# A change to a kernel

A Trainium2 kernel in Tile. Each change is traced through the code before it is run; then its result is given, and at the end why.

## The inputs

From the reference program:

~~~python
kernel_name = 'mk_decoder_preln_d2_seqx_r8_9a8519'
~~~

The reference program's inputs, by name, type and shape:

~~~text
x: float32 [16, 256, 128]
ctx_1024: float32 [16, 64, 128]
L0_attn_Wq: float32 [128, 1024]
L0_attn_Wk: float32 [128, 1024]
L0_attn_Wv: float32 [128, 1024]
L0_attn_Wo: float32 [1024, 128]
L0_attn_bo: float32 [128]
L0_xattn_W_lin: float32 [256, 128]
L0_xattn_b_lin: float32 [128]
L0_xattn_W_gate: float32 [256, 128]
L0_xattn_b_gate: float32 [128]
L0_ffn_ln_gamma: float32 [128]
L0_ffn_ln_beta: float32 [128]
L0_ffn_router_w: float32 [128, 8]
L0_ffn_gate_up_w: float32 [8, 128, 1024]
L0_ffn_down_w: float32 [8, 512, 128]
L0_ffn_shared_gate_up_w: float32 [128, 256]
L0_ffn_shared_down_w: float32 [128, 128]
L1_attn_qkv_w: float32 [384, 128]
L1_attn_qkv_b: float32 [384]
L1_attn_out_w: float32 [128, 128]
L1_attn_out_b: float32 [128]
L1_xattn_w_q: float32 [128, 128]
L1_xattn_w_kv: float32 [256, 128]
L1_xattn_w_out: float32 [128, 128]
L1_xattn_b_out: float32 [128]
L1_ffn_gate_w: float32 [128, 8]
L1_ffn_wg: float32 [8, 128, 64]
L1_ffn_wu: float32 [8, 128, 64]
L1_ffn_wd: float32 [8, 64, 128]
L1_ffn_sg: float32 [128, 128]
L1_ffn_su: float32 [128, 128]
L1_ffn_sd: float32 [128, 128]
~~~

## The kernel

This version passes the check below. Parts that the changes do not touch are left out, as marked.

~~~python
import math
from contextlib import ExitStack
import concourse.bass as bass
import concourse.tile as tile
from concourse import mybir
from concourse.masks import make_identity
from concourse._compat import with_exitstack
F32 = mybir.dt.float32
I32 = mybir.dt.int32
AF = mybir.ActivationFunctionType
ALU = mybir.AluOpType
AX = mybir.AxisListType
PSUM = bass.MemoryType.PSUM
P = 128
B, N, D = 16, 256, 128
S = 64
T = B * N
CH = 512
NCHUNK = T // CH
TPC = CH // P
H = 16
E = 8
NT = T // P
NTILE = 2 * NT + E - 1
EARLY_C = 6
EARLY = -(-(2 * CH * EARLY_C - E * (P - 1)) // P)
LATE = NTILE - EARLY
# ... lines 28 to 33 stand in the diff
    for i in range(n + max(lags)):
        for stage, lag in zip(stages, lags):
# ... lines 36 to 39 left out
    for piece in background:
        piece()
@with_exitstack
def kernel_body(ctx: ExitStack, tc: tile.TileContext, a: dict, out: bass.AP):
# ... lines 44 to 47 left out
    small = ctx.enter_context(tc.tile_pool(name="small", bufs=4))
    def load(pool, shape, src, tag, queue=None):
        t = pool.tile(list(shape), F32, tag=tag, name=tag)
        (queue or nc.sync).dma_start(t, src)
        return t
    def row_of(src):
        return src.rearrange("(o d) -> o d", o=1).partition_broadcast(P)
# ... lines 55 to 57 left out
    def load_x(c):
        nc.sync.dma_start(
# ... lines 60 to 67 stand in the diff
    nc.vector.memset(ones, 1.0)
    nhalf = const.tile([P, TPC], F32, tag="nhalf", name="nhalf")
# ... lines 70 to 72 left out
    def layernorm_stats(src, tag):
# ... lines 74 to 84 left out
    def normalise(dst, src, tag):
        mv, rstd = layernorm_stats(src, tag)
        for t in range(TPC):
            nc.vector.tensor_scalar(
                dst[:, t, :], src[:, t, :], mv[:, t, 0:1], rstd[:, t : t + 1],
                ALU.subtract, ALU.mult,
            )
# ... lines 92 to 98 stand in the diff
            xn = work.tile([P, TPC, D], F32, tag="xn", name=f"xn_{tag}")
        normalise(xn, x[c], tag)
# ... lines 101 to 107 stand in the diff
            return small.tile(list(shape), F32, tag=f"r{nt}_{what}", name=f"{what}_{tag}", bufs=2)
        def first_max(src, k, dst):
            m = new(f"m{k}", (P, nt))
            nc.vector.tensor_reduce(m, src, AX.X, ALU.max)
            eq = new(f"eq{k}")
            nc.vector.tensor_tensor(eq, src, bc(m), ALU.is_equal)
# ... lines 114 to 120 stand in the diff
            return m, dst
        m1, oh1 = first_max(lg, 1, out1)
        yield None
        rest = new("rest")
        nc.vector.scalar_tensor_tensor(rest, oh1, -BIG, lg, ALU.mult, ALU.add)
        m2, oh2 = first_max(rest, 2, out2)
        dm = new("dm", (P, nt))
        nc.vector.tensor_tensor(dm, m2, m1, ALU.subtract)
        yield oh1, oh2, dm
    def shares(dm, w1, w2, e2):
        nc.scalar.activation(e2, dm, AF.Exp)
        nc.vector.tensor_scalar(w1, e2, 1.0, None, ALU.add)
        nc.vector.reciprocal(w1, w1)
        nc.vector.tensor_tensor(w2, e2, w1, ALU.mult)
    def route(lg, tag):
        oh1, oh2, dm = list(choice(lg, TPC, tag))[-1]
        def new(what):
            return small.tile([P, TPC], F32, tag=f"r_{what}", name=f"{what}_{tag}", bufs=2)
        w1, w2, e2 = new("w1"), new("w2"), new("e2")
# ... lines 140 to 147 left out
    def logits_of(psum_pool, ptag, srcT, rw, tag):
# ... lines 149 to 153 left out
        lg = small.tile([P, TPC, E], F32, tag="r_lg", name=f"lgs_{tag}", bufs=2)
        nc.vector.tensor_copy(lg, pl)
        return lg
    def weights_T(dst, psum_pool, ptag, comb, tag):
        pc = psum_pool.tile([E, CH], F32, tag=ptag, name=f"cT_{tag}")
        for t in range(TPC):
# ... lines 160 to 169 stand in the diff
    with ExitStack() as ph:
        DH = 64
        NPAIR = H // 2
        apool = ph.enter_context(tc.tile_pool(name="w_a0", bufs=1))
        wq = load(apool, [P, H * DH], a["L0_attn_Wq"], "wq", nc.scalar)
        wk = load(apool, [P, H * DH], a["L0_attn_Wk"], "wk", nc.scalar)
        bob = load(apool, [P, D], row_of(a["L0_attn_bo"]), "bob")
# ... lines 177 to 193 left out
        bet = load(wpool, [P, 1], a["L0_ffn_ln_beta"].rearrange("(d o) -> d o", o=1), "bet")
        rw0 = load(wpool, [P, E], a["L0_ffn_router_w"], "rw0")
        sgu0 = load(wpool, [P, 2 * P], a["L0_ffn_shared_gate_up_w"], "sgu0")
        sdn0 = load(wpool, [P, D], a["L0_ffn_shared_down_w"], "sdn0")
        for c in range(2, NCHUNK):
            load_x(c)
# ... lines 200 to 218 stand in the diff
            "dn0",
        )
        strip = apool.tile([P, H, 2 * P], F32, tag="strip", name="strip0")
        def bias_strips():
            disti, dist = strip[:, H - 1, :].bitcast(I32), strip[:, H - 2, :]
            nc.gpsimd.iota(disti, [[-1, 2 * P]], base=P, channel_multiplier=1)
            nc.vector.tensor_copy(dist, disti)
            base = (2.0**8) ** (1.0 / H)
            for h in (*range(H - 2), H - 1, H - 2):
# ... lines 228 to 230 left out
                nc.gpsimd.affine_select(
                    strip[:, h, :], strip[:, h, :], [[-1, 2 * P]], ALU.is_ge, BIG,
                    base=P, channel_multiplier=1,
                )
        xtp = ph.enter_context(tc.tile_pool(name="xt_a0", bufs=2))
        qkvp = ph.enter_context(tc.tile_pool(name="qkv_a0", bufs=2))
        pp = ph.enter_context(tc.tile_pool(name="p_a0", bufs=8))
        ps_s = ph.enter_context(tc.tile_pool(name="ps_s0", bufs=4, space=PSUM))
        ps_m = ph.enter_context(tc.tile_pool(name="ps_m0", bufs=3, space=PSUM))
# ... lines 240 to 242 left out
        def stats(c, t0, what="a0"):
            if t0 == 0:
                lnv[what, c] = small.tile(
                    [P, TPC, 2], F32, tag=f"ln_mv_{what}", name=f"mv_{what}_{c}", bufs=2
                )
            for t in (t0, t0 + 1):
                st = small.tile([P, 6], F32, tag="ln_st0", name=f"st_{what}_{c}_{t}")
                nc.vector.bn_stats(st, x[c][:, t, :])
                nc.vector.bn_aggr(lnv[what, c][:, t, :], st)
        def root(c, what, scale=1.0, shift=LN_EPS):
# ... lines 253 to 257 left out
        def centred(c, what, dst, engine):
            mv, rstd = lnv[what, c], lnv["r", what, c]
            for t in range(TPC):
                engine.tensor_scalar(
                    dst[:, t, :], x[c][:, t, :], mv[:, t, 0:1], rstd[:, t : t + 1],
                    ALU.subtract, ALU.mult,
                )
        def shifted(c, what, dst):
            mv, rstd = lnv[what, c], lnv["r", what, c]
            nb = small.tile([P, TPC], F32, tag="nb", name=f"nb_{what}_{c}", bufs=2)
# ... lines 268 to 274 stand in the diff
            root(c, "a0")
            lnv[c] = work.tile([P, TPC, D], F32, tag="xn", name=f"xn_a0_{c}")
            centred(c, "a0", lnv[c], engine or nc.gpsimd)
        def biased(c):
            nc.gpsimd.tensor_tensor(
                x[c], x[c], bob.unsqueeze(1).to_broadcast([P, TPC, D]), ALU.add
# ... lines 281 to 385 left out
        def values(u):
# ... lines 387 to 389 left out
            for jt, c0 in ((0, 0), (1, P)):
                for h in (2 * pair, 2 * pair + 1):
                    rows = slice((h % 2) * DH, (h % 2 + 1) * DH)
# ... lines 393 to 405 left out
        ctxT = wpool.tile([P, B * S], F32, tag="ctxT", name="ctxT")
        half_of = wpool.tile([P, 2], F32, tag="half_of", name="half_of")
        before = wpool.tile([P, P], F32, tag="before", name="before")
        first = wpool.tile([P, E], F32, tag="first", name="first")
        chosen = fp.tile([P, 2, NT, E], F32, tag="chosen", name="chosen")
        slot = fp.tile([P, 2, NT], F32, tag="slot", name="slot")
        slot_in = fp.tile([P, 2, NT], I32, tag="slot_in", name="slot_in")
# ... lines 413 to 419 stand in the diff
        tab_b = fp.tile([1, 2, LATE], I32, tag="tab_b", name="tab_b")
        puts, tabled, room = [], {}, {"m": ps_m}
        def front_constants():
            nc.gpsimd.affine_select(
                half_of, ones[:, 0:2], [[-S, 2]], ALU.is_ge, 0.0, base=0, channel_multiplier=1
            )
            nc.gpsimd.affine_select(
                half_of, half_of, [[S, 2]], ALU.is_ge, 0.0, base=S - 1, channel_multiplier=-1
            )
            nc.gpsimd.affine_select(
                before, ones[:, 0:P], [[1, P]], ALU.is_ge, 0.0, base=-1, channel_multiplier=-1
            )
            for dst, step, base in ((first, T, 0), (rev, -1, E)):
# ... lines 433 to 445 stand in the diff
                ALU.is_ge, 0.0, base=-1, channel_multiplier=0,
            )
# ... lines 448 to 460 left out
        def front_pieces(c):
            seqs = (2 * c, 2 * c + 1)
            t0 = c * TPC
            g = {}
            def held(what, shape, bufs=1):
                g[what] = fp.tile(list(shape), F32, tag=what, name=f"{what}_{c}", bufs=bufs)
                return g[what]
# ... lines 468 to 528 left out
                nc.vector.tensor_tensor(g["ex"], g["ex"], g.pop("sp"), ALU.mult)
# ... lines 530 to 562 left out
                    x[c], g["xn"], 0.5, x[c], ALU.mult, ALU.add
                )
# ... lines 565 to 571 stand in the diff
                held("xT", (P, CH))
                nc.scalar.activation(g["xT"], g.pop("tp"), AF.Identity, bias=bet, scale=gam)
# ... lines 574 to 578 left out
                    )
            def p_logits():
# ... lines 581 to 587 stand in the diff
            def p_second():
                oh1, oh2, dm = next(g["choice"])
                nc.vector.tensor_copy(gap[:, t0 : t0 + TPC], dm)
# ... lines 591 to 602 left out
            def p_pos():
                ts = slice(t0, t0 + TPC)
                row = held("row", (P, TPC, E))
# ... lines 606 to 608 left out
                for k in range(2):
                    at = held("at", (P, TPC, E), 2)
# ... lines 611 to 684 left out
        def new(what, shape):
            return fp.tile(list(shape), F32, tag=f"t_{what}", name=f"t_{what}")
        def mm_counts(tiles_seen):
            ps = tabled["ps"] = room["m"].tile(
                [P, E], F32, tag="m", name=f"counts_{tiles_seen}"
            )
            nc.tensor.matmul(ps, ones, seen[:, tiles_seen, :], start=True, stop=True)
        def tiles_of(what, less):
            cnt = new("cnt", (P, E))
            nc.vector.tensor_scalar(cnt, tabled.pop("ps"), -float(less), None, ALU.add)
# ... lines 695 to 699 left out
            nc.vector.tensor_reduce(num, big, AX.X, ALU.add)
        def starts_of(what, num):
            sq = new("sq", (P, E, E))
            nc.vector.tensor_tensor(
                sq, num.unsqueeze(1).to_broadcast([P, E, E]), lower, ALU.mult
            )
# ... lines 706 to 711 stand in the diff
            else:
                nc.vector.tensor_tensor(d, done[0:1, :], start[0:1, :], ALU.subtract)
                nc.vector.tensor_scalar(d, d, float(P), None, ALU.mult)
# ... lines 715 to 735 stand in the diff
            return row
        def early_pieces():
            def table():
                tiles_of("num_a", P - 1)
                starts_of("start_a", tabled["num_a"])
            def table2():
                start = tabled["start_a"]
                row = entries(tab_a, EARLY, start, None)
                nc.vector.tensor_copy(tab_a[:, 1, :], row)
                done = tabled["done"] = new("done", (P, E))
# ... lines 746 to 749 left out
        def late_pieces():
            def table():
                tiles_of("num_b", 0)
                left = new("left", (P, E))
                nc.vector.tensor_tensor(left, tabled["num_b"], tabled["done"], ALU.subtract)
                starts_of("start_b", left)
                tabled["left"] = left
            def table2():
                row = entries(tab_b, LATE, tabled["start_b"], tabled["done"])
# ... lines 759 to 811 stand in the diff
        with tc.manual_schedule(engines=ordered):
            for t0 in (0, 2):
                stats(0, t0)
            normed(0, nc.vector)
# ... lines 816 to 826 left out
            side = {}
            def plan(first, pieces):
                for k, piece in enumerate(pieces):
                    side.setdefault(first + k, []).append(piece)
# ... lines 831 to 839 left out
            for i in range(steps):
# ... lines 841 to 894 left out
                if at(1):
                    exponentials(at(1), 1)
                if at(5):
# ... lines 898 to 909 stand in the diff
            return (tab_a, i) if i < EARLY else (tab_b, i - EARLY)
        def fetch(i):
            tab, k = entry(i)
            r = nc.values_load(
# ... lines 914 to 920 stand in the diff
            tab, k = entry(i)
# ... lines 922 to 938 stand in the diff
                tab[0:1, 0, k : k + 1], engines=[mybir.EngineType.PE], min_val=0, max_val=E - 1
            )
            state[i]["e"] = e
            xT, gu = state[i].pop("xT"), state[i].pop("gu")
            for what, pool, lo in (("g", ps_g, 0), ("u", ps_u, F0)):
                ps = state[i][what] = pool.tile(
# ... lines 945 to 958 left out
        def down(i):
            s = state[i]
            ps = s["y"] = ps_m.tile([P, D], F32, tag="m", name=f"y0_{i}")
            for f in range(NF0):
                nc.tensor.matmul(
                    ps, s["hT"][:, f, :],
                    dn0[:, bass.ds(s["e"], 1), f, :].rearrange("p e d -> p (e d)"),
# ... lines 966 to 974 stand in the diff
                weights(i)
            for i in range(AHEAD):
# ... lines 977 to 979 left out
            for i in range(NTILE + 2):
# ... lines 981 to 992 left out
                if 0 <= i - 2 < NTILE:
                    down(i - 2)
                if i + 1 < NTILE:
                    turned(i + 1)
                if i < NTILE:
                    gated(i)
# ... lines 999 to 1135 stand in the diff
                st = small.tile([P, 6], F32, tag="ln_st0", name=f"st_a1_{b}_{t}")
                nc.vector.bn_stats(st, x[b // 2][:, b % 2 * 2 + t, :])
                nc.vector.bn_aggr(lnv[b][:, t, :], st)
        def normed(b, engine=None):
            mv = lnv.pop(b)
            ve = small.tile([P, 2], F32, tag="ln_ve1", name=f"ve_a1_{b}", bufs=2)
            nc.gpsimd.tensor_scalar(ve, mv[:, :, 1], LN_EPS, None, ALU.add)
            rstd = small.tile([P, 2], F32, tag="ln_rstd1", name=f"rstd_a1_{b}", bufs=2)
            nc.gpsimd.tensor_tensor(rstd, ve, nhalf[:, 0:2], ALU.pow)
            xn = lnv[b] = xtp.tile([P, 2, D], F32, tag="xn1", name=f"xn_a1_{b}")
            xs = x[b // 2][:, tiles_of(b), :]
            for t in range(2):
                (engine or nc.gpsimd).tensor_scalar(
                    xn[:, t, :], xs[:, t, :], mv[:, t, 0:1], rstd[:, t : t + 1],
# ... lines 1150 to 1156 stand in the diff
            xn = lnv.pop(b)
            for t in range(2):
                nc.tensor.transpose(ps[:, t * P : (t + 1) * P], xn[:, t, :], ident)
        def turned(b):
            xnT[b] = xtp.tile([P, N], F32, tag="xnT", name=f"xnT1_{b}")
            nc.scalar.copy(xnT[b], m_of.pop(("x", b)))
# ... lines 1163 to 1175 left out
        def qk_out(b, which, g0):
            ps = m_of.pop(("qk", b, which, g0))
            for u in range(2):
                dst = qk[b][which][:, g0 + u, :]
# ... lines 1180 to 1212 left out
                on[b] = qkvp.tile([P, 2, H, DH1], F32, tag="on", name=f"on1_{b}")
# ... lines 1214 to 1221 left out
            ps = m_of["on", b] = ps_m.tile([P, 2, P], F32, tag="m", name=f"onT1_{b}")
# ... lines 1223 to 1233 left out
        def y_out(b):
            xs = x[b // 2][:, (b % 2) * 2 : (b % 2) * 2 + 2, :]
# ... lines 1236 to 1238 left out
        def scores(u):
# ... lines 1240 to 1243 left out
            for it in range(2):
                for h, g, r in heads_of(s4):
                    rows = slice(r * 32, (r + 1) * 32)
# ... lines 1247 to 1250 left out
        def greatest(u, i):
            b, h = u[0], heads_of(u[1])[i][0]
            ps = ps_of.pop((b, h))
            pr = pr_of[b, h] = pp.tile([P, 2, N], F32, tag="pr", name=f"p1_{b}_{h}")
            nm = nm_of[b, h] = small.tile([P, 2], F32, tag="nm1", name=f"nm1_{b}_{h}", bufs=8)
# ... lines 1256 to 1262 stand in the diff
        def exponentials(u, i):
            b, h = u[0], heads_of(u[1])[i][0]
            pr, nm = pr_of[b, h], nm_of.pop((b, h))
            for it in range(2):
                nc.scalar.activation(
                    pr[:, it, :], pr[:, it, :], AF.Exp, bias=nm[:, it : it + 1], scale=-1.0
# ... lines 1269 to 1294 left out
        def values_out(u):
            b, s4 = u
            if s4 == 0:
                oa[b] = qkvp.tile([P, NQ, N], F32, tag="oa", name=f"oa1_{b}")
            nc.scalar.copy(oa[b][:, s4, :], o_of.pop((b, s4)))
        ordered = {
# ... lines 1301 to 1329 stand in the diff
                "pS pT0 dG0 pT1 dT0 dG1 pM0 aE0 aT1 aM0 dG3 pM1 dM0 dG2 dM1 pV aM1 pT2 pT3 aE1 aE2"
                " dT2 aT3 aV pM2 dM2 aM2 aE3 dX"
            )
            units = [(b, s4) for b in range(B) for s4 in range(NQ)]
            n = len(units)
            for i in range(n + 6):
                b, p = divmod(i, NQ)
                nxt, last = b + 1, b - 1
                def at(lag):
# ... lines 1339 to 1361 left out
                def piece(k, part):
# ... lines 1363 to 1368 left out
                parts = {
# ... lines 1370 to 1375 left out
                    "dM": lambda k: piece(k, 1),
                    "dX": lambda k: [what(b2) for what, b2 in ahead.get(i, [])],
                    "aE": lambda k: lagged(0, exponentials, k),
                    "aT": lambda k: lagged(1, flipped, k, nc.scalar.copy),
                    "aV": lambda k: lagged(2, values_out),
                    "aM": lambda k: piece(k, 2),
# ... lines 1382 to 1387 stand in the diff
        prp = ph.enter_context(tc.tile_pool(name="pr_l1", bufs=6))
        ptp = ph.enter_context(tc.tile_pool(name="pt_l1", bufs=2))
        hbp = ph.enter_context(tc.tile_pool(name="hb_l1", bufs=2))
        lnp = ph.enter_context(tc.tile_pool(name="ln_l1", bufs=4))
        ps_s = ph.enter_context(tc.tile_pool(name="ps_sl1", bufs=1, space=PSUM))
        ps_m = ph.enter_context(tc.tile_pool(name="ps_ml1", bufs=2, space=PSUM))
# ... lines 1394 to 1396 left out
        held = {}
# ... lines 1398 to 1400 left out
        def stats(what, c, half):
            if ("mv", what, c) not in held:
                held["mv", what, c] = lnp.tile(
                    [P, TPC, 2], F32, tag=f"mv_{what}", name=f"mv_{what}_{c}"
                )
            for t in (2 * half, 2 * half + 1):
                st = small.tile([P, 6], F32, tag="ln_st0", name=f"st_{what}_{c}_{t}")
                nc.vector.bn_stats(st, x[c][:, t, :])
                nc.vector.bn_aggr(held["mv", what, c][:, t, :], st)
# ... lines 1410 to 1417 left out
                nb = held["nb", c] = lnp.tile([P, TPC], F32, tag="nb", name=f"nb_{c}")
# ... lines 1419 to 1472 left out
            t = xtp.tile([P, H, S // 2], F32, tag="half", name=f"half_{u}")
# ... lines 1474 to 1480 left out
            nc.vector.tensor_reduce(sm, held.pop(("half", u))[:, :, 0 : S // 4], AX.X, ALU.add)
# ... lines 1482 to 1563 left out
            nc.vector.tensor_copy(lg, held.pop(("lg", c)))
# ... lines 1565 to 1675 left out
        PLAN = (
# ... lines 1677 to 1685 left out
        plan = [part.split(":") for part in PLAN.split()]
# ... lines 1687 to 1693 left out
_AS_THEY_ARE = [
# ... lines 1695 to 1705 left out
    got = {n: np.ascontiguousarray(inputs[n]) for n in _AS_THEY_ARE}
# ... lines 1707 to 1711 left out
    bias = np.asarray(inputs["L1_attn_qkv_b"]).reshape(16, 3, 8)
    w = [w[:, i].reshape(128, 128).T for i in range(3)]
    bias = [bias[:, i].reshape(1, 128) for i in range(3)]
# ... lines 1715 to 1740 left out
~~~

## The check

Each version is built for the chip and then run in the instruction-level simulator with its race detector on. The run must end, and the outputs must be finite and agree with the reference within bounds. A version can fail by a data race, a semaphore race, a deadlock, NaN or inf, wrong values, a read of memory that it has not written, or a refusal by the build. The simulator fills memory that was never written with NaN and refuses most reads of bytes that still belong to an earlier tile. Tile gives a tile its slot at its first write; tiles of one tag take their slots in the order in which the code first writes them, while other ready work may be reordered; a deadlock over slots is found when the kernel is built.

## Change 1, to the kernel above

~~~diff
--- before.py
+++ after.py
@@ -28,6 +28,8 @@
 ROWS = E * T + (E - 1) * P
 LN_EPS = 1e-5
 BIG = 1e30
+W = D + 2
+DUMP = 2 * T
 def pipelined(units, stages, lags, background=()):
     background = list(background)
     n = len(units)
@@ -60,8 +62,8 @@
             x[c], x_rows[c * CH : (c + 1) * CH, :].rearrange("(t p) d -> p t d", p=P)
         )
     load_x(0)
-    rows_in = tc.dram_tile([ROWS, D], F32, name="rows_in")
-    rows_out = tc.dram_tile([NTILE * P, D], F32, name="rows_out")
+    rows_in = tc.dram_tile([ROWS, W], F32, name="rows_in")
+    rows_out = tc.dram_tile([DUMP + 2 * P, D], F32, name="rows_out")
     ident = const.tile([P, P], F32, tag="ident", name="ident")
     make_identity(nc, ident)
     ones = const.tile([P, P], F32, tag="ones", name="ones")
@@ -92,7 +94,7 @@
     def transposed(psum_pool, ptag, src, tag):
         ps = psum_pool.tile([P, CH], F32, tag=ptag, name=f"tp_{tag}")
         for t in range(TPC):
-            nc.tensor.transpose(ps[:, t * P : (t + 1) * P], src[:, t, :], ident)
+            nc.tensor.transpose(ps[:, t * P : (t + 1) * P], src[:, t, 0:D], ident)
         return ps
     def normed_T(dst, psum_pool, ptag, c, tag, xn=None):
         if xn is None:
@@ -101,7 +103,7 @@
         nc.scalar.copy(dst, transposed(psum_pool, ptag, xn, tag))
     wpool = ctx.enter_context(tc.tile_pool(name="w_rest", bufs=1))
     rev = const.tile([P, E], F32, tag="rev", name="rev")
-    def choice(lg, nt, tag, out1=None, out2=None):
+    def choice(lg, nt, tag, out1=None, out2=None, best=None):
         def bc(t):
             return t.unsqueeze(2).to_broadcast([P, nt, E])
         def new(what, shape=(P, nt, E)):
@@ -114,7 +116,7 @@
             nc.vector.tensor_tensor(
                 eq, eq, rev.unsqueeze(1).to_broadcast([P, nt, E]), ALU.mult
             )
-            mi = new(f"mi{k}", (P, nt))
+            mi = new(f"mi{k}", (P, nt)) if k == 2 or best is None else best
             nc.vector.tensor_reduce(mi, eq, AX.X, ALU.max)
             dst = eq if dst is None else dst
             nc.vector.tensor_tensor(dst, eq, bc(mi), ALU.is_equal)
@@ -160,10 +162,9 @@
             nc.tensor.transpose(pc[:, t * P : (t + 1) * P], comb[:, t, :], ident)
         nc.vector.tensor_copy(dst, pc)
     slots = ctx.enter_context(tc.tile_pool(name="slots", bufs=1))
-    slot_out = slots.tile([P, 2, NT], I32, tag="slot_out", name="slot_out")
     weight = slots.tile([P, 2, NT], F32, tag="weight", name="weight")
     moe0 = ExitStack()
-    fp = moe0.enter_context(tc.tile_pool(name="front", bufs=1))
+    fp = moe0.enter_context(tc.tile_pool(name="front", bufs=1, side="right"))
     F0 = 512
     NF0 = F0 // P
     w0pool = moe0.enter_context(tc.tile_pool(name="w_f0", bufs=1, side="right"))
@@ -200,19 +201,20 @@
         wqk1 = load(wpool, [P, 2, 4, P], a["L1_attn_wqk"], "wqk1")
         wv1 = load(wpool, [P, D], a["L1_attn_wv"], "wv1")
         bqk1 = load(wpool, [P, 8], a["L1_attn_bqk"].rearrange("o w g p -> p (o w g)"), "bqk1")
-        bv1 = load(wpool, [1, D], a["L1_attn_bv"], "bv1")
         wo1 = wpool.tile([P, D], F32, tag="wo1", name="wo1")
         for s4 in range(4):
             for g in range(4):
                 at, h = (s4 * 4 + g) * 8, 4 * g + (g + s4) % 4
                 nc.sync.dma_start(wo1[at : at + 8, :], a["L1_attn_wo"][h * 8 : h * 8 + 8, :])
-        bo1 = load(wpool, [1, D], a["L1_attn_out_b"].rearrange("(o d) -> o d", o=1), "bo1")
-        zero = apool.tile([P, 2 * P], F32, tag="zero", name="zero")
+        zero = apool.tile([P, 2, W], F32, tag="zero", name="zero")
         nc.gpsimd.memset(zero, 0.0)
+        dump = apool.tile([P, 2], I32, tag="dump", name="dump")
+        nc.gpsimd.iota(dump, [[1, 2]], base=DUMP, channel_multiplier=2)
+        nc.gpsimd.tensor_copy(zero[:, :, D], dump)
         for r in range(0, ROWS, 2 * P):
             n = min(2 * P, ROWS - r)
             nc.sync.dma_start(
-                rows_in[r : r + n, :].rearrange("(p r) d -> p (r d)", p=P), zero[:, 0:n]
+                rows_in[r : r + n, :].rearrange("(p r) d -> p r d", p=P), zero[:, 0 : n // P, :]
             )
         dn0 = load(
             w0pool, [P, E, NF0, D], a["L0_ffn_down_w"].rearrange("e (c p) d -> p e c d", p=P),
@@ -268,7 +270,7 @@
             nc.vector.scalar_tensor_tensor(nb, mv[:, :, 0], -1.0, rstd, ALU.mult, ALU.mult)
             for t in range(TPC):
                 nc.scalar.activation(
-                    dst[:, t, :], x[c][:, t, :], AF.Identity, bias=nb[:, t : t + 1],
+                    dst[:, t, 0:D], x[c][:, t, :], AF.Identity, bias=nb[:, t : t + 1],
                     scale=rstd[:, t : t + 1],
                 )
         def normed(c, engine=None):
@@ -413,7 +415,9 @@
         seen = fp.tile([P, NT + 1, E], F32, tag="seen", name="seen")
         gap = fp.tile([P, NT], F32, tag="gap", name="gap")
         full = fp.tile([P, E, T // P], F32, tag="full", name="full")
-        tiles = fp.tile([1, EARLY, E], F32, tag="tiles", name="tiles")
+        tiles = fp.tile([P, EARLY, E], F32, tag="tiles", name="tiles")
+        twice = fp.tile([P, NT], F32, tag="twice", name="twice")
+        etab = fp.tile([P, NTILE], F32, tag="etab", name="etab")
         spare = fp.tile([1, LATE], F32, tag="spare", name="spare")
         lower = fp.tile([P, E, E], F32, tag="lower", name="lower")
         tab_a = fp.tile([1, 2, EARLY], I32, tag="tab_a", name="tab_a")
@@ -433,13 +437,14 @@
                 ti = small.tile([P, E], I32, tag="ints", name="ints")
                 nc.gpsimd.iota(ti, [[step, E]], base=base, channel_multiplier=0)
                 nc.gpsimd.tensor_copy(dst, ti)
-            for dst, pattern, base in (
-                (full, [[0, E], [P, T // P]], 0),
-                (tiles, [[1, EARLY], [0, E]], 0),
-                (spare, [[P, LATE]], E * T - (T * 2 // P - EARLY) * P),
+            for dst, pattern, base, each in (
+                (full, [[0, E], [P, T // P]], 0, 0),
+                (tiles, [[1, EARLY], [0, E]], 0, 0),
+                (twice, [[2 * P, NT]], 0, 2),
+                (spare, [[P, LATE]], E * T - (T * 2 // P - EARLY) * P, 0),
             ):
                 ti = fp.tile(list(dst.shape), I32, tag="ints", name="ints")
-                nc.gpsimd.iota(ti, pattern, base=base, channel_multiplier=0)
+                nc.gpsimd.iota(ti, pattern, base=base, channel_multiplier=each)
                 nc.gpsimd.tensor_copy(dst, ti)
             nc.gpsimd.affine_select(
                 lower, ones[:, 0 : E * E].rearrange("p (a b) -> p a b", a=E), [[1, E], [-1, E]],
@@ -565,7 +570,8 @@
             def p_root2():
                 root(c, "f0", 1.0 + LN_EPS, LN_EPS * LN_EPS)
             def p_centred2():
-                shifted(c, "f0", held("xn2", (P, TPC, D), 2))
+                shifted(c, "f0", held("xn2", (P, TPC, W), 2))
+                nc.vector.tensor_copy(g["xn2"][:, :, D], twice[:, t0 : t0 + TPC])
             def mm_turn2():
                 g["tp"] = transposed(room["m"], "m", g["xn2"], f"f0_{c}")
             def p_turned2():
@@ -581,7 +587,8 @@
                 nc.vector.tensor_copy(held("lg", (P, TPC, E)), g.pop("pl"))
                 ts = slice(t0, t0 + TPC)
                 g["choice"] = choice(
-                    g["lg"], TPC, f"f0_{c}", chosen[:, 0, ts, :], chosen[:, 1, ts, :]
+                    g["lg"], TPC, f"f0_{c}", chosen[:, 0, ts, :], chosen[:, 1, ts, :],
+                    g["xn2"][:, :, D + 1],
                 )
             def p_first():
                 next(g["choice"])
@@ -706,6 +713,7 @@
             start = tabled[what] = new(what, (P, E))
             nc.vector.tensor_reduce(start, sq, AX.X, ALU.add)
         def entries(tab, n, start, done):
+            at = slice(0, EARLY) if done is None else slice(EARLY, NTILE)
             d = new("d", (1, E))
             if done is None:
                 nc.vector.tensor_scalar(d, start[0:1, :], -float(P), None, ALU.mult)
@@ -715,21 +723,22 @@
             dd = new("dd", (1, E))
             nc.vector.tensor_copy(dd[:, 0:1], d[:, 0:1])
             nc.vector.tensor_tensor(dd[:, 1:E], d[:, 1:E], d[:, 0 : E - 1], ALU.subtract)
-            ge = new("ge", (1, EARLY, E))[:, 0:n, :]
+            ge = new("ge", (P, EARLY, E))[:, 0:n, :]
             nc.vector.tensor_tensor(
-                ge, tiles[:, 0:n, :], start[0:1, :].unsqueeze(1).to_broadcast([1, n, E]),
-                ALU.is_ge,
-            )
-            ex = new("ex", (1, EARLY))[:, 0:n]
+                ge, tiles[:, 0:n, :], start.unsqueeze(1).to_broadcast([P, n, E]), ALU.is_ge
+            )
+            ex = new("ex", (P, EARLY))[:, 0:n]
             nc.vector.tensor_reduce(ex, ge, AX.X, ALU.add)
+            nc.vector.tensor_scalar(etab[:, at], ex, -1.0, float(E + 1), ALU.mult, ALU.add)
             nc.vector.tensor_scalar(ex, ex, -1.0, None, ALU.add)
+            ge, ex = ge[0:1], ex[0:1]
             nc.vector.tensor_tensor(
                 ge, ge, dd.unsqueeze(1).to_broadcast([1, n, E]), ALU.mult
             )
             row = new("row", (1, EARLY))[:, 0:n]
             nc.vector.tensor_reduce(row, ge, AX.X, ALU.add)
             nc.vector.scalar_tensor_tensor(
-                row, tiles[:, 0:n, 0], float(P), row, ALU.mult, ALU.add
+                row, tiles[0:1, 0:n, 0], float(P), row, ALU.mult, ALU.add
             )
             nc.vector.scalar_tensor_tensor(row, ex, float(T), row, ALU.mult, ALU.add)
             nc.vector.tensor_copy(tab[:, 0, 0:n], ex)
@@ -759,53 +768,14 @@
                 total = new("total2", (1, 1))
                 nc.vector.tensor_reduce(total, tabled["left"][0:1, :], AX.X, ALU.add)
                 live = new("live", (1, LATE))
-                nc.vector.tensor_scalar(live, tiles[:, 0:LATE, 0], total, None, ALU.is_lt)
+                nc.vector.tensor_scalar(live, tiles[0:1, 0:LATE, 0], total, None, ALU.is_lt)
                 nc.vector.tensor_tensor(row, row, spare, ALU.subtract)
                 nc.vector.tensor_tensor(row, row, live, ALU.mult)
                 nc.vector.tensor_tensor(tab_b[:, 1, :], row, spare, ALU.add)
-            def moves():
-                late = tabled["late"] = new("late", (P, E))
-                done = tabled["done"]
-                nc.vector.tensor_tensor(late, tabled["start_b"], done, ALU.subtract)
-                nc.vector.tensor_scalar(
-                    late, late, float(EARLY), float(P), ALU.add, ALU.mult
-                )
-                gain = tabled["gain"] = new("gain", (P, E))
-                nc.vector.scalar_tensor_tensor(
-                    gain, tabled["start_a"], float(P), late, ALU.mult, ALU.subtract
-                )
-                nc.vector.tensor_tensor(late, late, first, ALU.subtract)
-                edge = tabled["edge"] = new("edge", (P, E))
-                nc.vector.scalar_tensor_tensor(
-                    edge, done, float(P), first, ALU.mult, ALU.add
-                )
-            def token(k, what):
-                prod = new("prod", (P, NT, E))
-                nc.vector.tensor_tensor(
-                    prod, chosen[:, k, :, :],
-                    tabled[what].unsqueeze(1).to_broadcast([P, NT, E]), ALU.mult,
-                )
-                got = new(f"of_{what}", (P, NT))
-                nc.vector.tensor_reduce(got, prod, AX.X, ALU.add)
-                return got
-            def result(k, part):
-                at = slot[:, k, :]
-                if part == 0:
-                    edge = token(k, "edge")
-                    nc.vector.tensor_tensor(edge, at, edge, ALU.is_lt)
-                    tabled["is"] = edge
-                elif part == 1:
-                    gain = token(k, "gain")
-                    nc.vector.tensor_tensor(gain, gain, tabled["is"], ALU.mult)
-                    nc.vector.tensor_tensor(at, at, gain, ALU.add)
-                else:
-                    late = token(k, "late")
-                    nc.vector.tensor_tensor(at, at, late, ALU.add)
-                    nc.vector.tensor_copy(slot_out[:, k, :], at)
-            return [
-                (lambda: mm_counts(NT), table), (None, table2), (None, moves),
-                *[(None, lambda k=k, q=q: result(k, q)) for k in range(2) for q in range(3)],
-            ]
+            def both():
+                e2 = new("e2", (P, NT))
+                shares(gap, weight[:, 1, :], weight[:, 0, :], e2)
+            return [(lambda: mm_counts(NT), table), (None, table2), (None, both)]
         ordered = {
             mybir.EngineType.PE, mybir.EngineType.DVE, mybir.EngineType.Activation
         }
@@ -898,12 +868,107 @@
                     values_out(at(5))
                 for _, post in more:
                     post()
+    lpool = ctx.enter_context(tc.tile_pool(name="w_late", bufs=1))
+    DH1 = D // H
+    wq_u = lpool.tile([P, D], F32, tag="wq_u", name="wq_u")
+    wk_u = lpool.tile([P, D], F32, tag="wk_u", name="wk_u")
+    for dst, src in ((wk_u, "L1_xattn_wk"), (wq_u, "L1_xattn_wq")):
+        for g in range(4):
+            nc.sync.dma_start(
+                dst[:, g * 32 : (g + 1) * 32].rearrange("p (r d) -> p r d", r=4),
+                a[src][:, g, :].rearrange("p (r k) -> p r k", r=4)[:, :, 0:DH1],
+            )
+    wvx = load(lpool, [P, D], a["L1_xattn_wv"], "wvx")
+    wox = load(lpool, [P, D], a["L1_xattn_wo"], "wox")
+    boxb = load(lpool, [P, D], row_of(a["L1_xattn_b_out"]), "boxb")
+    I1 = 64
+    rw1 = load(lpool, [P, E], a["L1_ffn_gate_w"], "rw1")
+    wg1 = load(lpool, [P, E, I1], a["L1_ffn_wg"].rearrange("e h i -> h e i"), "wg1")
+    wu1 = load(lpool, [P, E, I1], a["L1_ffn_wu"].rearrange("e h i -> h e i"), "wu1")
+    wd1 = load(
+        lpool, [P, E // 2, D],
+        a["L1_ffn_wd"].rearrange("e i h -> (e i) h").rearrange("(c p) h -> p c h", p=P),
+        "wd1",
+    )
+    sg1 = load(lpool, [P, P], a["L1_ffn_sg"], "sg1")
+    su1 = load(lpool, [P, P], a["L1_ffn_su"], "su1")
+    sd1 = load(lpool, [P, D], a["L1_ffn_sd"], "sd1")
+    kT = lpool.tile([P, B * S], F32, tag="kT", name="kTx")
+    vbd = lpool.tile([P, B, H // 2, 32], F32, tag="vbd", name="vbd")
+    nc.gpsimd.memset(vbd, 0.0)
+    hmask = lpool.tile([P, H], F32, tag="hmask", name="hmask")
+    nc.gpsimd.memset(hmask, 1.0)
+    nc.gpsimd.affine_select(
+        hmask, hmask, [[-DH1, H]], ALU.is_ge, 0.0, base=0, channel_multiplier=1
+    )
+    nc.gpsimd.affine_select(
+        hmask, hmask, [[DH1, H]], ALU.is_ge, 0.0, base=DH1 - 1, channel_multiplier=-1
+    )
+    rmask = lpool.tile([P, 4], F32, tag="rmask", name="rmask")
+    def late_constants(psum_pool, ptag):
+        nc.vector.tensor_reduce(
+            rmask, hmask.rearrange("p (g r) -> p r g", g=4), AX.X, ALU.max
+        )
+        ps = psum_pool.tile([P, D], F32, tag=ptag, name="pmean")
+        nc.tensor.matmul(ps, ones, wq_u, start=True, stop=True)
+        nc.vector.scalar_tensor_tensor(wq_u, ps, -1.0 / D, wq_u, ALU.mult, ALU.add)
+        for half in range(2):
+            cols = slice(half * 512, (half + 1) * 512)
+            ps = psum_pool.tile([P, 512], F32, tag=ptag, name=f"pkx_{half}")
+            nc.tensor.matmul(ps, wk_u, ctxT[:, cols], start=True, stop=True)
+            nc.scalar.copy(kT[:, cols], ps)
+        yield
+        for b4 in range(0, B, 4):
+            ps = psum_pool.tile([P, 4, 4, 2, 2, DH1], F32, tag=ptag, name=f"pvx_{b4}")
+            for k in range(4):
+                b = b4 + k
+                for u in range(2):
+                    nc.tensor.matmul(
+                        ps[u * S : (u + 1) * S, k].rearrange("p g m u d -> p (g m u d)"),
+                        ctxT[:, b * S : (b + 1) * S], wvx, start=True, stop=True,
+                    )
+            vb = vbd[:, b4 : b4 + 4, :, :].rearrange("p b (g m) c -> p b g m c", m=2)
+            for u in range(2):
+                for m in range(2):
+                    c0 = 2 * DH1 * m + DH1 * u
+                    rows = slice(u * S, (u + 1) * S)
+                    nc.vector.tensor_copy(
+                        vb[rows, :, :, m, c0 : c0 + DH1], ps[rows, :, :, m, u, :]
+                    )
+            yield
+    a1c = ExitStack()
+    cp = a1c.enter_context(tc.tile_pool(name="c_a1", bufs=1))
+    strip1 = cp.tile([P, H, 3 * P], F32, tag="strip", name="strip1")
+    disti = cp.tile([P, 3 * P], I32, tag="disti", name="disti1")
+    nc.gpsimd.iota(disti, [[-1, 3 * P]], base=P, channel_multiplier=1)
+    dist = cp.tile([P, 3 * P], F32, tag="dist", name="dist1")
+    ndist = cp.tile([P, 3 * P], F32, tag="ndist", name="ndist1")
+    vpad = []
+    for i in range(2):
+        vp = cp.tile([P, 2, H, 32], F32, tag=f"vpad{i}", name=f"vpad{i}")
+        nc.gpsimd.memset(vp, 0.0)
+        nc.gpsimd.memset(vp[:, :, :, DH1], 1.0)
+        vpad.append(vp)
+    bvb = load(cp, [P, D], row_of(a["L1_attn_bv"].rearrange("o d -> (o d)")), "bvb")
+    bob1 = load(cp, [P, D], row_of(a["L1_attn_out_b"]), "bob1")
+    qscale = -1.0 / math.sqrt(DH1)
+    bqs = cp.tile([P, 4], F32, tag="bqs", name="bqs1")
+    def strip_pieces():
+        def distances():
+            nc.vector.tensor_copy(dist, disti)
+            nc.vector.tensor_scalar(ndist, dist, -1.0, None, ALU.mult)
+            nc.vector.tensor_tensor(dist, dist, ndist, ALU.max)
+            nc.vector.tensor_scalar(bqs, bqk1[:, 0:4], qscale, None, ALU.mult)
+        def slopes(h0):
+            for h in (h0, h0 + 1):
+                nc.vector.tensor_scalar(strip1[:, h, :], dist, 0.5**h, None, ALU.mult)
+        return [distances, *[lambda h=h: slopes(h) for h in range(0, H, 2)]]
     with ExitStack() as ph:
         wk3 = ph.enter_context(tc.tile_pool(name="wk_f0", bufs=3))
         ps_g = ph.enter_context(tc.tile_pool(name="ps_gf0", bufs=2, space=PSUM))
         ps_u = ph.enter_context(tc.tile_pool(name="ps_uf0", bufs=2, space=PSUM))
         ps_m = ph.enter_context(tc.tile_pool(name="ps_mf0", bufs=4, space=PSUM))
-        state = {}
+        state, stores = {}, []
         room["m"] = ps_m
         AHEAD = 8
         def entry(i):
@@ -914,7 +979,7 @@
                 tab[0:1, 1, k : k + 1], engines=[mybir.EngineType.SP], min_val=0,
                 max_val=ROWS - P,
             )
-            xr = fp.tile([P, D], F32, tag="xr", name=f"xr_{i}", bufs=AHEAD)
+            xr = wk3.tile([P, W], F32, tag="xr", name=f"xr_{i}", bufs=AHEAD)
             nc.sync.dma_start(xr, rows_in[bass.ds(r, P), :])
             state.setdefault(i, {})["xr"] = xr
         def weights(i):
@@ -922,17 +987,25 @@
             e = nc.values_load(
                 tab[0:1, 0, k : k + 1], engines=[mybir.EngineType.SP], min_val=0, max_val=E - 1
             )
-            gu = w0pool.tile([P, 2 * F0], F32, tag="gu", name=f"gu_{i}", bufs=AHEAD - 1)
+            gu = wk3.tile([P, 2 * F0], F32, tag="gu", name=f"gu_{i}", bufs=AHEAD - 1)
             nc.sync.dma_start(
                 gu, a["L0_ffn_gate_up_w"][bass.ds(e, 1)].rearrange("e d f -> d (e f)")
             )
             state.setdefault(i, {})["gu"] = gu
         def turn(i):
             ps = state[i]["xp"] = ps_m.tile([P, P], F32, tag="m", name=f"xTr_{i}")
-            nc.tensor.transpose(ps, state[i].pop("xr"), ident)
+            nc.tensor.transpose(ps, state[i]["xr"][:, 0:D], ident)
         def turned(i):
             xT = state[i]["xT"] = wk3.tile([P, P], F32, tag="xTr", name=f"xTs_{i}")
             nc.scalar.activation(xT, state[i].pop("xp"), AF.Identity, bias=bet, scale=gam)
+        def targets(i):
+            xr = state[i].pop("xr")
+            at = wk3.tile([P, 1], F32, tag="at", name=f"at_{i}")
+            nc.vector.tensor_scalar(
+                at, xr[:, D + 1 : W], etab[:, i : i + 1], xr[:, D : D + 1], ALU.is_equal, ALU.add
+            )
+            state[i]["to"] = wk3.tile([P, 1], I32, tag="to", name=f"to_{i}", bufs=6)
+            nc.vector.tensor_copy(state[i]["to"], at)
         def hidden(i):
             tab, k = entry(i)
             e = nc.values_load(
@@ -966,9 +1039,21 @@
                     start=(f == 0), stop=(f == NF0 - 1),
                 )
         def store(i):
-            yr = wk3.tile([P, D], F32, tag="yr", name=f"yr_{i}", bufs=4)
-            nc.vector.tensor_copy(yr, state.pop(i)["y"])
-            nc.sync.dma_start(rows_out[i * P : (i + 1) * P, :], yr)
+            s = state.pop(i)
+            yr = wk3.tile([P, D], F32, tag="yr", name=f"yr_{i}", bufs=6)
+            nc.vector.tensor_copy(yr, s["y"])
+            put = nc.gpsimd.indirect_dma_start(
+                out=rows_out, out_offset=bass.IndirectOffsetOnAxis(s["to"][:, 0:1], 0),
+                in_=yr, in_offset=None,
+            )
+            for other in stores:
+                tc.declare_no_dep(
+                    put.ins, other.ins,
+                    reason="a token's results have rows of their own, and those of no token are"
+                    " not read",
+                )
+            stores.append(put)
+        plan(steps + EARLY + 4, [(None, piece) for piece in strip_pieces()])
         assert 16 * (NCHUNK - 1) + 22 + 28 - steps < EARLY - AHEAD and max(side) - steps < NTILE
         with tc.manual_schedule(engines=ordered | {mybir.EngineType.SP}):
             for i in range(AHEAD - 1):
@@ -999,137 +1084,42 @@
                 for _, post in more:
                     post()
                 if i < NTILE:
+                    targets(i)
                     product(i)
                 if 0 <= i - 2 < NTILE:
                     store(i - 2)
-        e2 = wk3.tile([P, NT], F32, tag="e2", name="e2", bufs=1)
-        shares(gap, weight[:, 0, :], weight[:, 1, :], e2)
     moe0.close()
-    yp = ctx.enter_context(tc.tile_pool(name="y_f0", bufs=8))
-    lpool = ctx.enter_context(tc.tile_pool(name="w_late", bufs=1))
-    wqx = load(lpool, [P, 4, P], a["L1_xattn_wq"], "wqx")
-    wkx = load(lpool, [P, 4, P], a["L1_xattn_wk"], "wkx")
-    wvx = load(lpool, [P, D], a["L1_xattn_wv"], "wvx")
-    wox = load(lpool, [P, D], a["L1_xattn_wo"], "wox")
-    boxb = load(lpool, [P, D], row_of(a["L1_xattn_b_out"]), "boxb")
-    I1 = 64
-    rw1 = load(lpool, [P, E], a["L1_ffn_gate_w"], "rw1")
-    wg1 = load(lpool, [P, E, I1], a["L1_ffn_wg"].rearrange("e h i -> h e i"), "wg1")
-    wu1 = load(lpool, [P, E, I1], a["L1_ffn_wu"].rearrange("e h i -> h e i"), "wu1")
-    wd1 = load(
-        lpool, [P, E // 2, D],
-        a["L1_ffn_wd"].rearrange("e i h -> (e i) h").rearrange("(c p) h -> p c h", p=P),
-        "wd1",
-    )
-    sg1 = load(lpool, [P, P], a["L1_ffn_sg"], "sg1")
-    su1 = load(lpool, [P, P], a["L1_ffn_su"], "su1")
-    sd1 = load(lpool, [P, D], a["L1_ffn_sd"], "sd1")
-    DH1 = D // H
-    kT = lpool.tile([P, B * S], F32, tag="kT", name="kTx")
-    vbd = lpool.tile([P, B, H // 2, 32], F32, tag="vbd", name="vbd")
-    nc.gpsimd.memset(vbd, 0.0)
-    hmask = lpool.tile([P, H], F32, tag="hmask", name="hmask")
-    nc.gpsimd.memset(hmask, 1.0)
-    nc.gpsimd.affine_select(
-        hmask, hmask, [[-DH1, H]], ALU.is_ge, 0.0, base=0, channel_multiplier=1
-    )
-    nc.gpsimd.affine_select(
-        hmask, hmask, [[DH1, H]], ALU.is_ge, 0.0, base=DH1 - 1, channel_multiplier=-1
-    )
-    rmask = lpool.tile([P, 4], F32, tag="rmask", name="rmask")
-    wq_u = lpool.tile([P, D], F32, tag="wq_u", name="wq_u")
-    wk_u = lpool.tile([P, D], F32, tag="wk_u", name="wk_u")
-    def late_constants(psum_pool, ptag):
-        for dst, src in ((wk_u, wkx), (wq_u, wqx)):
-            nc.vector.tensor_copy(
-                dst.rearrange("p (g r d) -> p g r d", g=4, r=4),
-                src.rearrange("p g (r k) -> p g r k", r=4)[:, :, :, 0:DH1],
-            )
-        nc.vector.tensor_reduce(
-            rmask, hmask.rearrange("p (g r) -> p r g", g=4), AX.X, ALU.max
+    yp = ctx.enter_context(tc.tile_pool(name="y_f0", bufs=4, side="right"))
+    fetched = {}
+    def gather(b):
+        y2 = fetched[b] = yp.tile([P, 2, 2, D], F32, tag="y2", name=f"y2_{b}")
+        nc.sync.dma_start(
+            y2.rearrange("p t k d -> p t (k d)"),
+            rows_out[2 * N * b : 2 * N * (b + 1), :].rearrange(
+                "(t p k) d -> p t (k d)", t=2, k=2
+            ),
         )
-        ps = psum_pool.tile([P, D], F32, tag=ptag, name="pmean")
-        nc.tensor.matmul(ps, ones, wq_u, start=True, stop=True)
-        nc.vector.scalar_tensor_tensor(wq_u, ps, -1.0 / D, wq_u, ALU.mult, ALU.add)
-        for half in range(2):
-            cols = slice(half * 512, (half + 1) * 512)
-            ps = psum_pool.tile([P, 512], F32, tag=ptag, name=f"pkx_{half}")
-            nc.tensor.matmul(ps, wk_u, ctxT[:, cols], start=True, stop=True)
-            nc.scalar.copy(kT[:, cols], ps)
-        for b4 in range(0, B, 4):
-            ps = psum_pool.tile([P, 4, 4, 2, 2, DH1], F32, tag=ptag, name=f"pvx_{b4}")
-            for k in range(4):
-                b = b4 + k
-                for u in range(2):
-                    nc.tensor.matmul(
-                        ps[u * S : (u + 1) * S, k].rearrange("p g m u d -> p (g m u d)"),
-                        ctxT[:, b * S : (b + 1) * S], wvx, start=True, stop=True,
-                    )
-            vb = vbd[:, b4 : b4 + 4, :, :].rearrange("p b (g m) c -> p b g m c", m=2)
-            for u in range(2):
-                for m in range(2):
-                    c0 = 2 * DH1 * m + DH1 * u
-                    rows = slice(u * S, (u + 1) * S)
-                    nc.vector.tensor_copy(
-                        vb[rows, :, :, m, c0 : c0 + DH1], ps[rows, :, :, m, u, :]
-                    )
-    fetched = {}
-    def gather(c, t):
-        tt = c * TPC + t
-        y2 = fetched[tt] = yp.tile([P, 2, D], F32, tag="y2", name=f"y2_{tt}")
-        for k in range(2):
-            nc.gpsimd.indirect_dma_start(
-                out=y2[:, k, :], out_offset=None, in_=rows_out,
-                in_offset=bass.IndirectOffsetOnAxis(slot_out[:, k, tt : tt + 1], 0),
-            )
-    def collect(c, t):
-        tt = c * TPC + t
-        y2 = fetched.pop(tt)
-        for k in range(2):
-            nc.vector.scalar_tensor_tensor(
-                x[c][:, t, :], y2[:, k, :], weight[:, k, tt : tt + 1], x[c][:, t, :],
-                ALU.mult, ALU.add,
-            )
+    def collect(b):
+        y2 = fetched.pop(b)
+        for t in range(2):
+            tt = 2 * b + t
+            xt = x[tt // TPC][:, tt % TPC, :]
+            for k in range(2):
+                nc.vector.scalar_tensor_tensor(
+                    xt, y2[:, t, k, :], weight[:, k, tt : tt + 1], xt, ALU.mult, ALU.add
+                )
     with ExitStack() as ph:
         NQ = H // 4
-        cp = ph.enter_context(tc.tile_pool(name="c_a1", bufs=1))
         xtp = ph.enter_context(tc.tile_pool(name="xt_a1", bufs=2))
         qkvp = ph.enter_context(tc.tile_pool(name="qkv_a1", bufs=2))
         pp = ph.enter_context(tc.tile_pool(name="p_a1", bufs=8))
         ps_s = ph.enter_context(tc.tile_pool(name="ps_s1", bufs=4, space=PSUM))
         ps_m = ph.enter_context(tc.tile_pool(name="ps_m1", bufs=3, space=PSUM))
         ps_o = ph.enter_context(tc.tile_pool(name="ps_o1", bufs=1, space=PSUM))
-        strip = cp.tile([P, H, 3 * P], F32, tag="strip", name="strip1")
-        disti = cp.tile([P, 3 * P], I32, tag="disti", name="disti1")
-        nc.gpsimd.iota(disti, [[-1, 3 * P]], base=P, channel_multiplier=1)
-        dist = cp.tile([P, 3 * P], F32, tag="dist", name="dist1")
-        ndist = cp.tile([P, 3 * P], F32, tag="ndist", name="ndist1")
-        nc.vector.tensor_copy(dist, disti)
-        nc.vector.tensor_scalar(ndist, dist, -1.0, None, ALU.mult)
-        nc.vector.tensor_tensor(dist, dist, ndist, ALU.max)
-        for h in range(H):
-            nc.vector.tensor_scalar(strip[:, h, :], dist, 0.5**h, None, ALU.mult)
-        vpad = []
-        for i in range(2):
-            vp = cp.tile([P, 2, H, 32], F32, tag=f"vpad{i}", name=f"vpad{i}")
-            nc.gpsimd.memset(vp, 0.0)
-            nc.gpsimd.memset(vp[:, :, :, DH1], 1.0)
-            vpad.append(vp)
-        bvb = cp.tile([P, D], F32, tag="bvb", name="bvb1")
-        bob = cp.tile([P, D], F32, tag="bob", name="bob1")
-        qscale = -1.0 / math.sqrt(DH1)
-        bqs = cp.tile([P, 4], F32, tag="bqs", name="bqs1")
-        nc.vector.tensor_scalar(bqs, bqk1[:, 0:4], qscale, None, ALU.mult)
         xnT, qk, oa, on, lnv = {}, {}, {}, {}, {}
         ps_of, pr_of, nm_of, tp_of, pT_of, o_of, m_of = ({} for _ in range(7))
         def tiles_of(b):
             return slice(b % 2 * 2, b % 2 * 2 + 2)
-        def gathered(b):
-            for t in range(2):
-                gather(b // 2, b % 2 * 2 + t)
-        def collected(b):
-            for t in range(2):
-                collect(b // 2, b % 2 * 2 + t)
         def stats(b):
             lnv[b] = small.tile([P, 2, 2], F32, tag="ln_mv1", name=f"mv_a1_{b}", bufs=3)
             for t in range(2):
@@ -1150,7 +1140,7 @@
                     ALU.subtract, ALU.mult,
                 )
             nc.gpsimd.tensor_tensor(
-                xs, xs, bob.unsqueeze(1).to_broadcast([P, 2, D]), ALU.add
+                xs, xs, bob1.unsqueeze(1).to_broadcast([P, 2, D]), ALU.add
             )
         def turn(b):
             ps = m_of["x", b] = ps_m.tile([P, N], F32, tag="m", name=f"tp_a1_{b}")
@@ -1256,7 +1246,7 @@
             for it in range(2):
                 nc.vector.tensor_tensor_reduce(
                     out=pr[:, it, :], in0=ps[:, it, :],
-                    in1=strip[:, h, (1 - it) * P : (1 - it) * P + N],
+                    in1=strip1[:, h, (1 - it) * P : (1 - it) * P + N],
                     scale=1.0, scalar=3e38, op0=ALU.add, op1=ALU.min,
                     accum_out=nm[:, it : it + 1],
                 )
@@ -1301,29 +1291,30 @@
             mybir.EngineType.PE, mybir.EngineType.DVE, mybir.EngineType.Activation
         }
         with tc.manual_schedule(engines=ordered):
-            for dst, src in ((bvb, bv1), (bob, bo1)):
-                pb = ps_m.tile([P, D], F32, tag="m", name="pbias1")
-                nc.tensor.matmul(pb, ones[0:1, 0:P], src, start=True, stop=True)
-                nc.scalar.copy(dst, pb)
-            late_constants(ps_m, "m")
-            gathered(0)
-            collected(0)
+            consts = late_constants(ps_m, "m")
+            for b in range(3):
+                gather(b)
+            for _ in range(4):
+                next(consts)
+            collect(0)
             stats(0)
+            collect(1)
             normed(0, nc.vector)
-            gathered(1)
+            stats(1)
             turn(0)
             turned(0)
+            list(consts)
             for g0 in (0, 2):
                 for which in range(2):
                     qk_mm(0, which, g0)
                     qk_out(0, which, g0)
+            normed(1, nc.vector)
             v_mm(0)
             v_out(0)
-            gathered(2)
-            ahead = {0: [(collected, 1), (stats, 1), (lambda b: normed(b, nc.vector), 1)]}
+            ahead = {}
             for b in range(2, B):
-                for what, lead in ((gathered, 8), (collected, 5), (stats, 4), (normed, 3)):
-                    if what is not gathered or b > 2:
+                for what, lead in ((gather, 10), (collect, 5), (stats, 4), (normed, 3)):
+                    if what is not gather or b > 2:
                         step = 4 * b - 4 - lead
                         ahead.setdefault(max(1, step), []).append((what, b))
             ORDER = (
@@ -1382,6 +1373,7 @@
                 }
                 for part in ORDER.split():
                     parts[part[:2]](int(part[2:] or 0))
+    a1c.close()
     with ExitStack() as ph:
         xtp = ph.enter_context(tc.tile_pool(name="xt_l1", bufs=2))
         ftp = ph.enter_context(tc.tile_pool(name="ft_l1", bufs=3))
~~~

### Trace

1. The hunks in order.
 - Constants `W` = 130 and `DUMP` = 8192. `rows_in` becomes [33664, 130] and `rows_out` [8448, 128].
 - `transposed` slices 0:D, and `choice` gains `best`.
 - `slot_out` goes and `fp` moves to the right side. `bv1` and `bo1` go.
 - `zero` becomes [P, 2, W] with a `dump` column.
 - `shifted` writes 0:D. `tiles` grows to P partitions, and `twice` and `etab` are new. `xn2` gets width W.
 - `entries` fills `etab`. `moves`, `token` and `result` go, and `both` is new.
 - `lpool` and `cp` open before the expert phase, and strip work joins `side`.
 - `xr` and `gu` move to `wk3`. `targets` is new, and `store` becomes a scatter with `declare_no_dep`.
 - `gather` and `collect` take a sequence through `yp`, and the start of attention 1 is reordered.

2. Filler rows. `iota(dump, [[1, 2]], base=DUMP, channel_multiplier=2)` gives 8192 + 2p + j, and `zero[:, :, D]` takes it after the memset. Column D+1 stays 0.
 ROWS = 32768 + 896 = 33664. The loop has 131 blocks of 256 rows and a last one with n = 128, `zero[:, 0:1, :]`, which writes fillers 8192 + 2p. Shapes are [128, 2, 130] and [128, 1, 130] on both sides.
 Are the 128 targets of one tile distinct? Inside a block they are consecutive, and in the last block they are even and distinct. The DMA page's warning about a destination repeated in one scatter is met.

3. Token tags. `twice` has pattern `[[2 * P, NT]]` and multiplier 2, so partition p, tile tt holds 2(128tt + p), twice the token. `p_centred2` copies it to column D.
 Column D+1 is `best`, written by the reduce with k = 1 as mi1 = rev[e1] = 8 - e1. `bc(mi)` reads the same strided [P, TPC] view.
 Does the scatter see D+1 written? The put lines are left out, but the put needs slots, which come from `p_pos` after both choices, so `p_first` precedes it.

4. `entries`. EARLY = ceil((6144 - 1016)/128) = 41 and LATE = 30. `ge` is now [P, n, E]. `start` is [P, E] and comes from a matmul with `ones`, so every partition holds the same counts.
 `ex` counts starts not above the tile, which is e + 1, and `etab` = -(e+1) + 9 = 8 - e. The slices 0:41 and 41:71 match n. Then `ge, ex = ge[0:1], ex[0:1]` restores the one-partition work with `dd` [1, E], and `tiles[0:1, ...]` feeds `row`. No shape disagrees.

5. `targets(i)`: (xr[D+1] == etab[i]) + xr[D]. A token in its first expert's tile gets 2·token + 1, and in its second 2·token. A filler holds 0 against `etab` in 1..8, so it goes to its dump row.
 `both` passes `weight[:, 1, :]` as w1, the first choice, and `weight[:, 0, :]` as w2, which agrees with k in `collect`.
 Both scalars are fp32 [P, 1] in SBUF, which the Trainium skill's VectorE page permits. Values reach 8447, exact in fp32, and the copy to I32 keeps them. The largest index 8447 is below 8448 rows.

6. Dead late tiles. `spare` starts at 32768 - 23·128 = 29824. At least 8192 - 41·128 = 2944 rows remain late, so at least 23 tiles are live and a dead index k >= 23 reads from row 32768 up. No token is put there. The last, k = 29, ends at 33664. They write only dump rows.

7. Are all result rows written? Each token has two different experts, hence rows 2·token and 2·token + 1, each once. `gather(b)` reads 512b to 512b + 511 as (t p k), token 256b + 128t + p, with tt = 2b + t. For b = 15 it ends at 8191. No dump row is read.

8. Two stores on the dump rows. `declare_no_dep` lifts the edge between every pair of stores. Do two stores overlap? Partial tiles start at multiples of 128 rows, so two in the same half of a 256-row block both write the last rows of that half. The DMA page says that two DMAs through one engine are not ordered.
 Store i and i+6 are tied by `yr`, bufs=6, but nearer ones are not, so an unordered write to the same DRAM bytes does exist. The bytes are never read, and the pair is declared explicitly with that reason. Whether the race detector honours the declaration is not in the printed lines. This stays open as the principal risk.

9. Slots in the expert phase. `xr` has 8 slots and is now read by `turn` and, later, by `targets(i)` at the end of trip i. The fetch line is left out.
 Even if fetch i+8 comes first in trip i, SP waits for DVE's `targets(i)`, and DVE needs only `xr` and weights that SP brought in earlier trips. No cycle shows.
 `to` has 6 slots and lives for three trips, and `at` is consumed at once. `state.pop(i)` in `store` follows `targets` by two trips. `turn` no longer pops `xr`, but `targets` does.

10. `side`. Strip pieces occupy steps+45 to steps+53, below NTILE = 71, so the assert holds for them and all run in the expert loop before attention 1. They are `(None, piece)` pairs, the existing form. `disti` is written by GpSimd before, and `bqk1` is loaded. Late pieces only shrink. `both` reads `gap` after every `p_second`, since it follows the count of all NT tiles.

11. Pools. Left order is `lpool`, `cp`, `wk3`. `wk3` closes first, then the attention 1 pools, then `a1c`. On the right `w0pool` and `fp` close with `moe0`, and `yp` opens after. Nesting is proper on both sides.
 `lpool` adds about 31 KiB and `cp` about 38 KiB to the expert phase, after `apool` with its strip, and the q/k/v and probability pools, have closed. `gu`'s 28 KiB only changes pool. The full total cannot be formed because tiles are left out.

12. Attention 1. `late_constants` yields five times: four `next` calls run kT and three value blocks, and `list(consts)` runs the last block. `wk_u` and `wq_u` now come by DMA with the same [g, r, 0:8] selection as the old copy.
 `bvb` and `bob1` are broadcast loads, and `normed` names `bob1`.
 `yp` has 4 slots: gathers 0 to 2 come first and `collect(0)` and `collect(1)` release two. Step 1 collects 2, then gathers 3, and step 2 gathers 4. At most three are live.
 `xn1` has two slots: `normed(2)` at step 1 reuses xn_0, which `turn(0)` has read.

13. The addressing, tags, weights and slots all close. The riskiest new access is the scatter in `store` on shared dump rows. It rests on `declare_no_dep` and on `gather` ending at row 8191. Second comes the SBUF total, which cannot be formed. A pass is forecast, with a data race as the main alternative.

Verdict before the run: it passes the check (chance of passing: 66 in 100).

### Result

The version failed with a data race.

~~~text
RaceCondition: Single-core race (core 0)
WRITE(rows_out_79) without proper synchronization with prior op WRITE(rows_out_79) that updates DMASW4_49 to 256, but this WRITE only waited on DMASW4_49 >= 240. Both are SDMA packets (numbered per (queue, engine) ring, over the whole run, in the order their producers registered them): prior is packet #124 on SWDGE queue 0 (qPoolDynamic) engine 12; current is packet #125 on SWDGE queue 0 (qPoolDynamic) engine 12: same ring (engine 12), but no packet from #124 up to (not including) #125 carries DMB or WB, and a bit on the later packet itself orders nothing before it. Remedy: DMB or WB on the ea [cut]
Prior Instruction I-13863 :  PL DMACopy wait:S[DVE_49]>=2014 out=[dt.float32@rows_out_79_set:[[128, 8448], [1, 128]]] in=[dt.float32@yr_60_13859_set:[[128, 128], [1, 128]], dt.int32@to_60_13721_set:[[1, 128], [1, 1]], R[Pool_last_index_13861]] queue=qPoolDynamic mode=Copy oob_is_err=True cce_op=AluOpType.bypass single_packet=False ant_dge_precooked=False  update:S[DMASW4_49]+=16
Current Instruction I-13918 :  PL DMACopy wait:S[DVE_49]>=2019 out=[dt.float32@rows_out_79_set:[[128, 8448], [1, 128]]] in=[dt.float32@yr_61_13914_set:[[128, 128], [1, 128]], dt.int32@to_61_13788_set:[[1, 128], [1, 1]], R[Pool_last_index_13916]] queue=qPoolDynamic mode=Copy oob_is_err=True cce_op=AluOpType.bypass single_packet=False ant_dge_precooked=False  update:S[DMASW5_49]+=16
~~~

## Trying a fix

Step 8 found it: the stores of `yr_60` and `yr_61` both write `rows_out_79` dump rows. The second waited for `DMASW4_49` at 240, while the first raises it to 256. `declare_no_dep` removes the edge but not the overlap, so each tile needs its own dump rows.

~~~diff
--- before.py
+++ after.py
@@ -64,5 +64,5 @@
     load_x(0)
     rows_in = tc.dram_tile([ROWS, W], F32, name="rows_in")
-    rows_out = tc.dram_tile([DUMP + 2 * P, D], F32, name="rows_out")
+    rows_out = tc.dram_tile([DUMP + 2 * P * NTILE, D], F32, name="rows_out")
     ident = const.tile([P, P], F32, tag="ident", name="ident")
     make_identity(nc, ident)
@@ -1006,5 +1006,9 @@
             )
             state[i]["to"] = wk3.tile([P, 1], I32, tag="to", name=f"to_{i}", bufs=6)
-            nc.vector.tensor_copy(state[i]["to"], at)
+            off = wk3.tile([P, 1], F32, tag="off", name=f"off_{i}")
+            nc.vector.tensor_scalar(
+                off, xr[:, D : D + 1], float(DUMP), float(2 * P * i), ALU.is_ge, ALU.mult
+            )
+            nc.vector.tensor_tensor(state[i]["to"], at, off, ALU.add)
         def hidden(i):
             tab, k = entry(i)
~~~

Token tags stay below 8192 and keep their rows. Filler tags move by 256i, so no two stores name one row; the largest target is 26367, inside 26368 rows and exact in fp32. Besides the larger `rows_out`, the new costs are one [P, 1] tag in `wk3` and one more VectorE instruction per tile. The remaining risk is a fault this race hid, such as a `gather` that does not wait for every store, or in attention 1. Chance of passing: 80 in 100.

The patched version passed the check.

The pass confirms that disjoint dump rows end the overlap with `declare_no_dep` still in place; the patched version was not run on a chip. This cures the fault, since every store now names rows of its own. It gives up DRAM space, 26368 rows of `rows_out` in place of 8448, and one more VectorE instruction per tile. As `yr` has 6 slots, an offset of 256 times i mod 6 in `off` would likely also do, with fewer rows; no run tested that.

## Why change 1 failed

The rule comes from the message and the DMA page: one ring does not order two writes, so the stores here, with no semaphore wait between them, need disjoint target rows. The earlier kernel had them, since it stored tile i to its own `rows_out[i * P : (i + 1) * P, :]`.

On a chip, `gather` reads no row past 8191, so either order of those writes leaves the result unchanged: only the checker objects.

The trace in hindsight. Step 8 found the pair and its missing order: "an unordered write to the same DRAM bytes does exist". It left open, as the principal risk, whether the race detector honours the declaration. Step 13 forecast a pass all the same, resting it on `declare_no_dep` and on `gather` ending at row 8191; that forecast is the false step. The run answers the open question: the pair was declared, and the detector still reported it, unread bytes included.

Step 8 looked at partial tiles alone. Dead late tiles share dump rows too: if k=28 and k=29 are dead, they meet although they lie in different halves, because the last block's `zero[:, 0 : n // P, :]` spreads even rows over both. No run reported that pair, and the patched version separates it as well.

The SBUF total left open in step 11 did no harm: the patched version keeps those pools and builds.

To carry over. When a change removes the dependency between two DMA writes, check that their target rows, dump rows included, are disjoint, or that a semaphore wait still orders the two; a reason such as "not read" orders no writes for the race detector.
